# A change to a kernel

A Trainium2 kernel in raw Bass. Each change is traced through the code before it is run; then its result is given, and at the end why.

## The inputs

From the reference program:

~~~python
kernel_name = 'mk_gnn_resnorm_d2_gnn_r32_b40e53'
~~~

The reference program's inputs, by name, type and shape:

~~~text
x: float32 [1250, 512]
src: int32 [20000]
dst: int32 [20000]
edge_attr_32: float32 [20000, 32]
edge_attr_4: float32 [20000, 4]
L0_gnn_W: float32 [512, 512]
L0_gnn_b: float32 [512]
L0_gnn_a: float32 [1024, 1]
L1_gnn_W_pre0: float32 [128, 128]
L1_gnn_b_pre0: float32 [128]
L1_gnn_W_pre1: float32 [128, 128]
L1_gnn_W_nd0: float32 [128, 128]
L1_gnn_b_nd0: float32 [128]
L1_gnn_W_nd1: float32 [128, 128]
L1_gnn_W_g1: float32 [256, 256]
L1_gnn_b_g1: float32 [256]
L1_gnn_W_g2: float32 [256, 256]
L1_gnn_b_g2: float32 [256]
L1_gnn_W_f1: float32 [32, 32]
L1_gnn_W_f2: float32 [32, 512]
L1_gnn_W_s1: float32 [384, 32]
L1_gnn_W_s2: float32 [32, 512]
L1_gnn_W_o0: float32 [128, 128]
L1_gnn_b_o0: float32 [128]
L1_gnn_W_o1: float32 [128, 128]
~~~

## The kernel

This version passes the check below. Parts that the changes do not touch are left out, as marked.

~~~python
import numpy as np
import concourse.bass as bass
from concourse import mybir
from contextlib import ExitStack
F32 = mybir.dt.float32
F32R = mybir.dt.float32r
I32 = mybir.dt.int32
ALU = mybir.AluOpType
ACT = mybir.ActivationFunctionType
AX = mybir.AxisListType
N, D, E = 1250, 512, 20000
MUL, HID, EA, SH = 128, 32, 32, 4
P = 128
NB = -(-N // P)
NPAD = NB * P
LASTN = N - (NB - 1) * P
EP = 125
EC = E // EP
GE = 2 * P
NG = (E + NB * (GE - 1)) // GE
NT = 2 * NG
ROW = EA + SH + 2
IL, JD = EA, EA + SH + 1
XT = D + 2
TC, ONE = D, D + 1
TW = D + 3 * MUL
R = 4
U = 8
assert NG % U == 0 and U % R == 0
# ... lines 30 to 33 left out
def build(nc, x, src, dst, edge_rows, W, b, a, W_pre0, b_pre0, W_pre1, W_nd0, b_nd0, W_nd1, W_g1, b_g1,
          W_g2, b_g2, W_f1, W_f2, W_s1, W_s2, W_o0, b_o0, W_o1, out):
    ctx = ExitStack()
    with ctx:
        def sb(name, shape, dt=F32, scope=ctx):
            return scope.enter_context(nc.sbuf_tensor(name, shape, dt))
        def sem(name):
            return ctx.enter_context(nc.semaphore(name))
        def after(eng, s_, count):
            if not (isinstance(count, int) and count <= 0):
                eng.wait_ge(s_, count)
# ... lines 45 to 59 left out
        bnd_bc = sb("bnd_bc", [P, MUL])
        bo_bc = sb("bo_bc", [P, MUL])
# ... lines 62 to 72 left out
        ws1 = sb("ws1", [P, 3, HID])
        ws1ab = sb("ws1ab", [P, HID])
        ws1c = sb("ws1c", [P, HID])
        w2 = sb("w2", [P, D])
        gblk = sb("gblk", [P, NG], I32)
        ring = sb("ring", [P, max(R * 2 * TW, U * 2 * XT)])
        er = ring[0:EP, 0:EC * ROW].rearrange("p (c w) -> p c w", w=ROW)
        xg = ring[:, 0:U * 2 * XT].rearrange("p (r k w) -> p r k w", r=U, k=2)
        xj = ring[:, 0:R * 2 * TW].rearrange("p (r k w) -> p r k w", r=R, k=2)
        ed = sb("ed", [P, U, 2, ROW])
        xt = sb("xt", [P, NB, D])
        s_bc = sb("s_bc", [P, NB, P])
# ... lines 85 to 91 stand in the diff
        si = sb("si", [EP, 2, EC], I32, scope=sorting)
        blk_i = sb("blk_i", [EP, EC], I32, scope=sorting)
        loc_i = sb("loc_i", [EP, EC], I32, scope=sorting)
        blk = sb("blk", [EP, EC], scope=sorting)
        oh10 = sb("oh10", [EP, NB, EC], scope=sorting)
        inc = sb("inc", [EP, NB, EC], scope=sorting)
        prev = sb("prev", [EP, NB], scope=sorting)
        rowtot = sb("rowtot", [EP, NB], scope=sorting)
# ... lines 100 to 126 left out
        ps = ctx.enter_context(nc.psum_tensor("ps", [P, 8, 512], F32))
# ... lines 128 to 152 left out
        with nc.Block() as block:
            @block.sync
            def _(sp):
                sp.dma_start(si[:, 0, :], src.rearrange("(p c) -> p c", p=EP)).then_inc(in_e, 16)
                sp.dma_start(si[:, 1, :], dst.rearrange("(p c) -> p c", p=EP)).then_inc(in_e, 16)
                sp.dma_start(er, edge_rows.rearrange("(p c) w -> p c w", p=EP)).then_inc(in_er, 16)
                sp.wait_ge(fill_ready, 1)
                sd = slots_d.rearrange("(p t) w -> p t w", p=P)
                for c in range(NT // 22):
                    sp.dma_start(sd[:, 22 * c:22 * c + 22, :], fill[:, :, :]).then_inc(filled, 16)
                sp.wait_ge(consts, 1)
                sp.dma_start(xt[:, 0:NB - 1, :], x[0:(NB - 1) * P, :].rearrange("(b p) n -> p b n", p=P)).then_inc(in_x, 16)
                sp.dma_start(xt[0:LASTN, NB - 1, :], x[(NB - 1) * P:N, :]).then_inc(in_x, 16)
                sp.wait_ge(filled, 16 * (NT // 22))
            @block.scalar
            def _(act):
# ... lines 169 to 172 left out
                for q in range(4):
                    act.dma_start(wf_diag[EA * q:EA * q + EA, HID * q:HID * q + HID], W_f1).then_inc(in_f, 16)
                act.preload_act_table_set("natural_log_exp_and_others")
            @block.gpsimd
            def _(g):
# ... lines 178 to 191 left out
                g.memset(fill[:, :, IL], -1.0).then_inc(fill_ready, 1)
# ... lines 193 to 200 left out
            def _(v):
# ... lines 202 to 209 left out
                link(v, v.tensor_tensor_scan(inc[:, :, :].rearrange("p b c -> p (b c)"),
                                             ones[0:EP, 0:1].to_broadcast([EP, NB * EC]),
                                             oh10[:, :, :].rearrange("p b c -> p (b c)"), 0.0, ALU.mult, ALU.add))
                link(v, v.memset(prev[:, 0:1], 0.0))
                link(v, v.tensor_copy(prev[:, 1:NB], inc[:, 0:NB - 1, EC - 1]))
                link(v, v.tensor_tensor(rowtot[:, :], inc[:, :, EC - 1], prev[:, :], ALU.subtract))
                v.sem_inc(rowtot_ready, 1)
                v.wait_ge(base_ready, 1)
                link(v, v.tensor_scalar(ngi[:, :], ps[:, 5, 0:NB], float(GE - 1), None, ALU.add))
                link(v, v.tensor_scalar(ngi[:, :], ngi[:, :], 8, None, ALU.arith_shift_right))
                link(v, v.tensor_copy(ngf[:, :], ngi[:, :]))
                link(v, v.tensor_tensor_scan(ngincl[:, :], ones10[:, :], ngf[:, :], 0.0, ALU.mult, ALU.add))
                link(v, v.tensor_tensor(start[:, :], ngincl[:, :], ngf[:, :], ALU.subtract))
                link(v, v.tensor_scalar(off[:, :], start[:, :], float(GE), -1.0, ALU.mult, ALU.add))
                link(v, v.tensor_tensor(off[0:EP, :], off[0:EP, :], ps[0:EP, 6, 0:NB], ALU.add))
                link(v, v.tensor_tensor(off[0:EP, :], off[0:EP, :], prev[:, :], ALU.subtract))
                link(v, v.tensor_tensor(inc[:, :, :], inc[:, :, :], off[0:EP, :].unsqueeze(2).to_broadcast([EP, NB, EC]), ALU.add))
                link(v, v.tensor_tensor(inc[:, :, :], inc[:, :, :], oh10[:, :, :], ALU.mult))
                link(v, v.tensor_reduce(slot[:, :], inc[:, :, :].rearrange("p b c -> p c b"), AX.X, ALU.add))
# ... lines 229 to 231 left out
                link(v, v.scalar_tensor_tensor(rowpos[:, :], slot_p[:, :], float(NT), slot_t[:, :], ALU.mult, ALU.add))
                v.wait_ge(in_er, 16)
                v.tensor_copy(er[:, :, IL], loc_i[:, :])
# ... lines 235 to 277 left out
        with nc.Block() as block:
            @block.vector
            def _(v):
                def rows(b, h):
                    cols = bass.ds(b * NS, NS)
# ... lines 283 to 286 left out
                    v.scalar_tensor_tensor(stage[:, h, :, 0:EA], ps[0:EP, 6, :].rearrange("p (c n) -> p c n", n=EA), 0.0,
                                           lf.rearrange("p (c n) -> p c n", n=EA), ALU.max, ALU.add).then_inc(hf_used, 1)
                    v.wait_ge(hf_used, b + 1)
                    v.sem_inc(staged, 1)
                def attention():
                    link(v, v.tensor_scalar(cnt[:, :], iota[:, 0:NG], start[:, 1:2], None, ALU.is_ge))
                    for q in range(2, NB):
                        link(v, v.scalar_tensor_tensor(cnt[:, :], iota[:, 0:NG], start[:, q:q + 1], cnt[:, :], ALU.is_ge, ALU.add))
                    link(v, v.tensor_copy(gblk[:, :], cnt[:, :]))
                    v.wait_ge(in_a, 48)
                    for c in range(4):
                        for h in range(2):
                            link(v, v.scalar_tensor_tensor(junk[:, :], W_sb[:, c, :], 1.0, a_bc[:, h, :], ALU.mult, ALU.mult,
                                                           accum_out=wa[:, c, h:h + 1]))
                    for h in range(2):
                        link(v, v.scalar_tensor_tensor(junk[:, :], b_bc[:, :], 1.0, a_bc[:, h, :], ALU.mult, ALU.mult,
                                                       accum_out=score0[:, h:h + 1]))
                    v.sem_inc(wa_ready, 1)
                def scores():
                    v.wait_ge(wabc_ready, 2)
                    v.wait_ge(in_x, 32)
                    for q in range(NB):
                        for h in range(2):
                            link(v, v.scalar_tensor_tensor(junk[:, :], xt[:, q, :], 1.0, wa_bc[:, h, :], ALU.mult, ALU.mult,
                                                           accum_out=score[:, h, q:q + 1]))
                    for h in range(2):
                        link(v, v.tensor_scalar(score[:, h, :], score[:, h, :], score0[:, h:h + 1], None, ALU.add))
                    v.sem_inc(score_ready, 1)
                    v.memset(xrow[:, ONE:ONE + 1], 1.0)
                    v.wait_ge(in_w, 16 * NLOADS)
                    v.tensor_tensor(ws1ab[:, :], ws1[:, 0, :], ws1[:, 1, :], ALU.add)
                    v.tensor_scalar(ws1c[:, :], ws1[:, 2, :], 1.0 / 3.0, None, ALU.mult)
                    v.tensor_scalar(w2[2 * HID:P, 3 * P:D], w2[2 * HID:P, 3 * P:D], 1.0 / 3.0 ** 0.5, None, ALU.mult)
                def embed(q):
# ... lines 321 to 323 left out
                    v.tensor_scalar(xrow[:, TC:TC + 1], score[:, 1, bass.ds(q, 1)], 1.0, None, ALU.mult).then_inc(xt_ready, 1)
                batches(v, rows, attention, scores, embed)
            @block.gpsimd
            def _(g):
                with g.Fori(0, EC // (2 * NS)) as i:
                    for h in range(2):
                        g.wait_ge(staged, i * 2 + (h + 1))
                        g.sem_inc(issue, 1)
# ... lines 332 to 337 left out
            def _(act):
                def hidden_f(b, h):
                    after(act, att_turned, b)
                    act.sem_inc(issue_a, 1)
                    act.activation(att.rearrange("p (c n) -> p c n", n=EA), er[:, bass.ds(b * NS, NS), 0:EA], ACT.Copy).then_inc(att_ready, 1)
# ... lines 343 to 376 left out
                def embed(q):
                    after(act, xs_turned, q)
                    act.sem_inc(issue_a, 1)
                    act.activation(xs, xt[:, bass.ds(q, 1), :].rearrange("p b n -> p (b n)"), ACT.Copy).then_inc(xs_ready, 1)
# ... lines 381 to 385 left out
            def _(pe):
                pe.wait_ge(in_f, 64)
                def hidden_f(b, h):
                    pe.wait_ge(att_ready, b + 1)
                    after(pe, attT_ready, b)
                    for q in range(4):
                        mm = pe.transpose(ps[:, 5, EP * q:EP * q + EP], att[:, P * q:P * q + P], ident[0:EP, 0:EP])
                    mm.then_inc(att_turned, 1)
                    pe.wait_ge(attT_ready, b + 1)
                    after(pe, hf_used, b)
                    for q in range(4):
                        mm = pe.matmul(ps[0:EP, 6, P * q:P * q + P], attT[:, EP * q:EP * q + EP], wf_diag, start=True, stop=True)
                    mm.then_inc(hf_ready, 1)
                def attention():
                    pe.wait_ge(wa_ready, 1)
                    for h in range(2):
                        for c in range(4):
                            mm = pe.matmul(ps[:, h, P * c:P * c + P], wa[:, c, h:h + 1].to_broadcast([P, P]), ident[:, :],
                                           start=True, stop=True)
                    mm.then_inc(wabc_ready, 1)
                def scores():
                    pe.wait_ge(score_ready, 1)
                    for q in range(NB):
                        mm = pe.matmul(ps[:, 2 + q // 4, P * (q % 4):P * (q % 4) + P],
                                       score[:, 0, q:q + 1].to_broadcast([P, P]), ident[:, :], start=True, stop=True)
                    mm.then_inc(sbc_ready, 1)
                def embed(q):
                    pe.wait_ge(xs_ready, q + 1)
                    after(pe, xsT_ready, q)
                    for c in range(4):
                        mm = pe.transpose(ps[:, 7, P * c:P * c + P], xs[:, P * c:P * c + P], ident[:, :])
                    mm.then_inc(xs_turned, 1)
# ... lines 418 to 420 left out
                    for c in range(4):
                        mm = pe.matmul(ps[:, 0, :], xsT[:, P * c:P * c + P], W_sb[:, c, :], start=(c == 0), stop=(c == 3))
                    mm.then_inc(xw_ready, 1)
                batches(pe, hidden_f, attention, scores, embed)
            @block.sync
            def _(sp):
                with sp.Fori(0, NB) as q:
                    sp.wait_ge(xt_ready, q + 1)
                    sp.dma_start(xt_d[bass.ds(q * P, P), :], xrow).then_inc(xt_out, 16)
                sp.wait_ge(xt_out, 16 * NB)
# ... lines 431 to 435 left out
        srow = sb("srow", [P, R, P], scope=sweep1)
        sv = sb("sv", [P, R, 2], scope=sweep1)
        z = sb("z", [P, R, 2], scope=sweep1)
        zl = sb("zl", [P, R, 2], scope=sweep1)
        ev = sb("ev", [P, R, 2], scope=sweep1)
        aw = sb("aw", [P, R, 2, P], scope=sweep1)
        ft = sb("ft", [2 * ROW, U, P], scope=sweep1)
        ed_in = [sem(f"ed_in{c}") for c in range(U)]
        xg_in = [sem(f"xg_in{c}") for c in range(U)]
# ... lines 445 to 455 left out
        ft_out = [sem(f"ft_out{c}") for c in range(U)]
        psFT = ps[0:2 * ROW, 4, 0:P]
        def pipelined(eng, *stages, count=NG, turn=U, ring=R):
            last = max(lag for lag, _ in stages)
            peel = turn * max(-(-last // turn), 1)
            for i in range(peel):
                for lag, step in stages:
                    if i >= lag:
                        step(i - lag, (i - lag) % turn, (i - lag) // ring + 1)
            with eng.Fori(0, (count - peel) // turn) as j:
                for i in range(turn):
                    for lag, step in stages:
                        g0 = peel + i - lag
                        step(j * turn + g0, g0 % turn, j * (turn // ring) + (g0 // ring + 1))
            for i in range(count, count + last):
                for lag, step in stages:
                    if i - lag < count:
                        step(i - lag, (i - lag) % turn, (i - lag) // ring + 1)
        def pairs(eng, *stages):
            pipelined(eng, *((lag, lambda q, c, n, step=step: step(q)) for lag, step in stages), count=NB // 2, turn=1, ring=1)
        def first(g, m):
            return isinstance(g, int) and g < m
        with nc.Block() as block:
            @block.sync
            def _(sp):
                def load(g, c, n):
                    if not first(g, U):
                        sp.wait_ge(a_done, g - (U - 1))
                        sp.wait_ge(ft_turned, g - (U - 1))
                    sp.dma_start(ed[:, c, :, :], sd2[:, bass.ds(g * 2, 2), :]).then_inc(ed_in[c], 16)
                def keep_turned(g, c, n):
                    sp.wait_ge(ft_ready, g + 1)
                    sp.dma_start(f_d[bass.ds(g * (2 * ROW), 2 * ROW), :], ft[:, c, :]).then_inc(ft_out[c], 16)
                pipelined(sp, (0, load), (U - 1, keep_turned), ring=U)
                for c in range(U):
                    sp.wait_ge(ft_out[c], NG // U * 16)
            @block.gpsimd
            def _(gp):
                def gather(g, c, n):
                    if not first(g, U):
                        gp.wait_ge(row_done, g - (U - 1))
                        gp.sem_inc(issue1, 1)
                    gp.wait_ge(ed_in[c], n * 16)
                    gp.sem_inc(issue1, 1)
                    for k in range(2):
                        gp.indirect_dma_start(xg[:, c, k, :], None, xt_d[:, :],
                                              bass.IndirectOffsetOnAxis(ap=ed[:, c, k, JD:JD + 1].bitcast(I32), axis=0))\
                          .then_inc(xg_in[c], 16)
                pipelined(gp, (0, gather), ring=U)
            @block.vector
            def _(v):
                def source_scores(g, c, n):
                    r = c % R
                    v.wait_ge(ed_in[c], n * 16)
                    v.wait_ge(srow_ready, g + 1)
                    for k in range(2):
                        ins = v.scalar_tensor_tensor(junk2[:, k, :], iota[:, :], ed[:, c, k, IL:IL + 1], srow[:, r, :],
                                                     ALU.is_equal, ALU.mult, accum_out=sv[:, r, k:k + 1])
                    ins.then_inc(s_done, 1)
                def add_target(g, c, n):
                    r = c % R
                    v.wait_ge(s_done, g + 1)
                    v.wait_ge(xg_in[c], n * 32)
                    v.tensor_tensor(z[:, r, :], sv[:, r, :], xg[:, c, :, TC], ALU.add).then_inc(z_done, 1)
                def leaky(g, c, n):
                    r = c % R
                    v.wait_ge(z_done, g + 1)
                    v.scalar_tensor_tensor(zl[:, r, :], z[:, r, :], SLOPE, z[:, r, :], ALU.mult, ALU.max).then_inc(zl_done, 1)
                def weighted_rows(g, c, n):
                    r = c % R
                    v.wait_ge(e_done, g + 1)
                    for k in range(2):
                        ins = v.tensor_scalar(aw[:, r, k, :], iota[:, :], ed[:, c, k, IL:IL + 1], ev[:, r, k:k + 1],
                                              ALU.is_equal, ALU.mult)
                    ins.then_inc(a_done, 1)
                def accumulate(g, c, n):
                    r = c % R
                    blk_r = v.value_load(gblk[0:1, bass.ds(g, 1)], min_val=0, max_val=NB - 1)
# ... lines 534 to 537 left out
                    dst_ = acc[:, bass.ds(blk_r, 1), :].rearrange("p b n -> p (b n)")
                    v.tensor_tensor(dst_, dst_, ps[:, 2 * u:2 * u + 2, :].rearrange("p b n -> p (b n)")[:, 0:D + 1],
                                    ALU.add).then_inc(acc_done, 1)
                pipelined(v, (0, source_scores), (1, weighted_rows), (0, add_target), (2, accumulate), (0, leaky), ring=U)
            @block.scalar
            def _(act):
                def exponential(g, c, n):
                    r = c % R
                    act.wait_ge(zl_done, g + 1)
                    act.activation(ev[:, r, :], zl[:, r, :], ACT.Exp).then_inc(e_done, 1)
                def block_scores(g, c, n):
                    r = c % R
                    after(act, s_done, g - (R - 1))
                    blk_r = act.value_load(gblk[0:1, bass.ds(g, 1)], min_val=0, max_val=NB - 1)
                    act.activation(srow[:, r, :], s_bc[:, bass.ds(blk_r, 1), :].rearrange("p b n -> p (b n)"), ACT.Copy).then_inc(srow_ready, 1)
                def turned_out(g, c, n):
                    act.wait_ge(ft_turned, g + 1)
                    if not first(g, U):
                        act.wait_ge(ft_out[c], n * 16 - 16)
                    act.activation(ft[:, c, :], psFT, ACT.Copy).then_inc(ft_ready, 1)
                pipelined(act, (0, block_scores), (1, exponential), (1, turned_out), ring=U)
            @block.tensor
            def _(pe):
                def row_sums(g, c, n):
                    r = c % R
# ... lines 563 to 566 left out
                    for k in range(2):
                        pe.matmul(ps[:, 2 * u, :], aw[:, r, k, :], xg[:, c, k, 0:D], start=(k == 0), stop=(k == 1))
                        mm = pe.matmul(ps[:, 2 * u + 1, 0:1], aw[:, r, k, :], xg[:, c, k, ONE:ONE + 1],
                                       start=(k == 0), stop=(k == 1))
                    mm.then_inc(row_done, 1)
                def turn_features(g, c, n):
                    pe.wait_ge(ed_in[c], n * 16)
                    after(pe, ft_ready, g)
                    pe.transpose(psFT, ed[:, c, :, :].rearrange("p k w -> p (k w)"), ident[:, :]).then_inc(ft_turned, 1)
                pipelined(pe, (0, turn_features), (0, row_sums), ring=U)
# ... lines 577 to 585 left out
        xT = sb("xT", [P, 4, GE], scope=nodes)
        sq = sb("sq", [P, 3, GE], scope=nodes)
        n1T = sb("n1T", [P, GE], scope=nodes)
        p0T = sb("p0T", [P, GE], scope=nodes)
        hT = sb("hT", [P, 2, GE], scope=nodes)
        gT = sb("gT", [P, 2, GE], scope=nodes)
        xgT = sb("xgT", [P, 3, GE], scope=nodes)
# ... lines 593 to 597 left out
        mv_ready = sem("mv_ready")
        sd_ready = sem("sd_ready")
        rstd_ready = sem("rstd_ready")
        x1_ready = sem("x1_ready")
        x1_copied = sem("x1_copied")
        xtr_ready = sem("xtr_ready")
        xT_ready = sem("xT_ready")
        sq_ready = sem("sq_ready")
# ... lines 606 to 611 stand in the diff
        hT_ready = sem("hT_ready")
        part_ready = sem("part_ready")
        P0_ready = sem("P0_ready")
        g_ready = sem("g_ready")
        gT_ready = sem("gT_ready")
        xg_ready = sem("xg_ready")
        xn_ready = sem("xn_ready")
        row_ready = sem("row_ready")
        self_ready = sem("self_ready")
        tab_out = sem("tab_out")
        psX, psP0, psG, psN, psP1 = ps[:, 0:2, :], ps[:, 2, :], ps[:, 3, :], ps[:, 4:6, :], ps[:, 6:8, 0:3 * MUL]
        with nc.Block() as block:
            @block.vector
            def _(v):
                def residual(q):
                    v.tensor_scalar(rcp[:, 0, :], acc[:, bass.ds(q * 2, 2), D], 1.0, None, ALU.mult).then_inc(rcp_ready, 1)
# ... lines 628 to 631 left out
                    for k in range(2):
                        ins = v.scalar_tensor_tensor(hb[:, k, :], acc[:, bass.ds(q * 2 + k, 1), 0:D].rearrange("p b n -> p (b n)"),
                                                     rcp[:, 1, k:k + 1], xt[:, bass.ds(q * 2 + k, 1), :].rearrange("p b n -> p (b n)"),
                                                     ALU.mult, ALU.add)
                    ins.then_inc(hb_ready, 1)
                    v.wait_ge(hb_ready, q + 1)
                    v.sem_inc(issue3, 1)
# ... lines 639 to 642 left out
                    v.sem_inc(issue3, 1)
# ... lines 644 to 646 left out
                def norm(q):
# ... lines 648 to 652 left out
                    for k in range(2):
                        ins = v.tensor_scalar(x1c[:, k, :], hb[:, k, :], mv[:, k, 0:1], rstd[:, k:k + 1], ALU.subtract, ALU.mult)
                    ins.then_inc(x1_ready, 1)
                def squares(q):
                    v.wait_ge(xT_ready, q + 1)
                    after(v, n1_ready, q)
                    v.tensor_tensor(sq[:, :, :], xT[:, 1:4, :], xT[:, 1:4, :], ALU.mult).then_inc(sq_ready, 1)
                    v.wait_ge(sq_ready, q * 3 + 1)
                    v.tensor_tensor(sq[:, 0, :], sq[:, 0, :], sq[:, 1, :], ALU.add).then_inc(sq_ready, 1)
                    v.wait_ge(sq_ready, q * 3 + 2)
                    v.tensor_tensor(sq[:, 0, :], sq[:, 0, :], sq[:, 2, :], ALU.add).then_inc(sq_ready, 1)
# ... lines 664 to 670 stand in the diff
                    v.tensor_tensor(xgT[:, :, :], xT[:, 1:4, :], gT[:, 1, :].unsqueeze(1).to_broadcast([P, 3, GE]), ALU.mult).then_inc(xg_ready, 1)
                def table_row(q):
                    v.wait_ge(xn_ready, q + 1)
                    v.wait_ge(p1_copied, q + 1)
                    after(v, tab_out, q * 16)
                    after(v, self_ready, q)
                    v.tensor_copy(tabrow[:, :, P:D], psN[:, :, P:D])
                    v.tensor_tensor(tabrow[:, :, 0:P], psN[:, :, 0:P], bnd_bc[:, :].unsqueeze(1).to_broadcast([P, 2, P]), ALU.add).then_inc(row_ready, 1)
                pairs(v, (1, squares), (2, table_row), (1, keep_p1), (0, residual), (0, norm), (1, gated))
            @block.scalar
            def _(act):
# ... lines 682 to 691 left out
                def p0_out(q):
                    act.wait_ge(pre_ready, q + 1)
                    act.activation(p0T[:, :], psP0[:, 0:GE], ACT.Identity, bias=bpre[:, 0:1]).then_inc(p0T_ready, 1)
                def p1_out(q):
                    act.wait_ge(p1_kept, q + 1)
                    after(act, tab_out, q * 16)
                    act.activation(tabrow[:, :, D:TW], psP1, ACT.Copy).then_inc(p1_copied, 1)
                def gate_hidden(q):
                    act.wait_ge(u_ready, q + 1)
                    for h in range(2):
                        ins = act.activation(hT[:, h, :], psG[:, GE * h:GE * h + GE], ACT.Silu, bias=bg1[:, h:h + 1])
                    ins.then_inc(hT_ready, 1)
                def part_out(q):
                    act.wait_ge(part_ready, q + 1)
                    act.activation(P0[:, bass.ds(q * 2, 2), :], psP0[:, GE:GE + 2 * HID].rearrange("p (k n) -> p k n", k=2), ACT.Copy).then_inc(P0_ready, 1)
                def gate_out(q):
                    act.wait_ge(g_ready, q + 1)
                    for h in range(2):
                        ins = act.activation(gT[:, h, :], psG[:, GE * h:GE * h + GE], ACT.Identity, bias=bg2[:, h:h + 1])
                    ins.then_inc(gT_ready, 1)
                def keep_self(q):
                    act.wait_ge(row_ready, q + 1)
                    act.activation(selfx[:, bass.ds(q * 2, 2), :], tabrow[:, :, 0:D], ACT.Copy).then_inc(self_ready, 1)
# ... lines 715 to 717 left out
            def _(pe):
                def turn_x(q):
                    pe.wait_ge(x1_ready, q + 1)
                    after(pe, xT_ready, q)
                    for c in range(4):
                        for k in range(2):
                            s_ = x1c[:, k, 0:P] if c == 0 else x1c[:, k, P + c - 1:D:3]
                            mm = pe.transpose(psX[:, c // 2, GE * (c % 2) + P * k:GE * (c % 2) + P * k + P], s_, ident[:, :])
                    mm.then_inc(xtr_ready, 1)
                def pre(q):
# ... lines 728 to 730 left out
                    pe.matmul(psP0[:, 0:GE], wpre0[:, :], xT[:, 0, :], start=True, stop=True)
                    for k in range(2):
                        for c in range(3):
                            mm = pe.matmul(psP1[:, k, P * c:P * c + P], xT[:, 1 + c, P * k:P * k + P], wpre1[:, :], start=True, stop=True)
                    mm.then_inc(pre_ready, 1)
                def gate1(q):
                    pe.wait_ge(n1_ready, q + 1)
                    after(pe, gT_ready, q)
                    for h in range(2):
                        pe.matmul(psG[:, GE * h:GE * h + GE], wg1[:, 0, P * h:P * h + P], xT[:, 0, :], start=True, stop=False)
                        mm = pe.matmul(psG[:, GE * h:GE * h + GE], wg1[:, 1, P * h:P * h + P], n1T[:, :], start=False, stop=True)
                    mm.then_inc(u_ready, 1)
                def part(q):
                    pe.wait_ge(p0T_ready, q + 1)
                    for k in range(2):
                        mm = pe.matmul(psP0[:, GE + HID * k:GE + HID * k + HID], p0T[:, P * k:P * k + P], ws1ab[:, :],
                                       start=True, stop=True)
                    mm.then_inc(part_ready, 1)
                def gate2(q):
                    pe.wait_ge(hT_ready, q + 1)
                    for h in range(2):
                        for c in range(2):
                            mm = pe.matmul(psG[:, GE * h:GE * h + GE], wg2[:, c, P * h:P * h + P], hT[:, c, :], start=(c == 0), stop=(c == 1))
                    mm.then_inc(g_ready, 1)
                def new_x(q):
                    pe.wait_ge(xg_ready, q + 1)
                    after(pe, row_ready, q)
                    for k in range(2):
                        pe.matmul(psN[:, k, 0:P], gT[:, 0, P * k:P * k + P], wnd0[:, :], start=True, stop=True)
                        for c in range(3):
                            mm = pe.matmul(psN[:, k, P * (c + 1):P * (c + 2)], xgT[:, c, P * k:P * k + P], wnd1[:, :], start=True, stop=True)
                    mm.then_inc(xn_ready, 1)
                pairs(pe, (1, pre), (1, gate1), (1, part), (1, gate2), (0, turn_x), (1, new_x))
            @block.sync
            def _(sp):
                def row_out(q):
                    sp.wait_ge(row_ready, q + 1)
                    sp.dma_start(tab_d[bass.ds(q * GE, GE), :].rearrange("(k p) w -> p k w", p=P), tabrow[:, :, :]).then_inc(tab_out, 16)
                pairs(sp, (0, row_out))
                sp.wait_ge(tab_out, 16 * (NB // 2))
            @block.gpsimd
            def _(gp):
                def keep_x1(q):
                    gp.wait_ge(x1_ready, q + 1)
                    gp.tensor_copy(x1[:, bass.ds(q * 2, 2), :], x1c[:, :, :]).then_inc(x1_copied, 1)
                pairs(gp, (0, keep_x1))
                gp.wait_ge(hb_ready, NB // 2)
                gp.memset(acc[:, :, :], 0.0)
        nodes.close()
        sweep2 = ExitStack()
        ilb = sb("ilb", [P, U, GE], scope=sweep2)
# ... lines 782 to 795 stand in the diff
        oh_ready = sem("oh_ready")
        ohT_ready = sem("ohT_ready")
        oh_sh_ready = sem("oh_sh_ready")
        pi_ready = sem("pi_ready")
        prod_ready = sem("prod_ready")
        ip_ready = sem("ip_ready")
        ipT_ready = sem("ipT_ready")
        p0c_ready = sem("p0c_ready")
        hid_ready = sem("hid_ready")
        abs_done = sem("abs_done")
        exp_done = sem("exp_done")
        ln_done = sem("ln_done")
# ... lines 808 to 816 stand in the diff
        psB, psI, psH = ps[:, 0:2, 0:3 * MUL], ps[:, 2, 0:GE], ps[0:2 * HID, 2, GE:GE + P]
        psS, psF, psA = ps[:, 3:5, :], ps[:, 5:7, :], ps[:, 7, :]
        with nc.Block() as block:
            @block.sync
            def _(sp):
                def load(g, c, n):
                    if not first(g, U):
                        sp.wait_ge(f_ready, g - (U - 1))
                        sp.wait_ge(oh_sh_ready, g - (U - 1))
                    sp.dma_start(ed[:, c, :, :], sd2[:, bass.ds(g * 2, 2), :]).then_inc(ed2[c], 16)
                    turned = f_d[bass.ds(g * (2 * ROW), 2 * ROW), :].rearrange("(k w) e -> k w e", k=2)
                    sp.dma_start(ilb[:, c, :].rearrange("p (k e) -> p k e", k=2), turned[:, IL, :].partition_broadcast(P)).then_inc(ed2[c], 16)
                    for k in range(2):
                        sp.dma_start(hcat[HID * (k + 2):HID * (k + 3), c, :], turned[k, 0:EA, :]).then_inc(ed2[c], 16)
                pipelined(sp, (0, load), ring=U)
            @block.gpsimd
            def _(gp):
                def gather(g, c, n):
                    r = c % R
                    gp.wait_ge(ed2[c], n * 64)
                    gp.sem_inc(issue2, 1)
# ... lines 838 to 857 stand in the diff
                    pe.wait_ge(prod_ready, g + 1)
                    after(pe, sp_done, g)
                    after(pe, ipT_ready, g)
                    for k in range(2):
                        for m in range(3):
                            mm = pe.matmul(psI[:, P * k:P * k + P], prod[:, k, P * m:P * m + P], ident[:, :], is_transpose=True,
                                           start=(m == 0), stop=(m == 2))
                    mm.then_inc(ip_ready, 1)
                def sums(k):
                    def step(g, c, n):
# ... lines 868 to 881 stand in the diff
                def hidden(g, c, n):
                    u = c % 2
# ... lines 884 to 892 stand in the diff
                    blk_r = pe.value_load(gblk[0:1, bass.ds(g, 1)], min_val=0, max_val=NB - 1)
# ... lines 894 to 901 stand in the diff
                    pe.wait_ge(sp_done, g + 1)
                    after(pe, s_copied, g)
                    after(pe, msg_ready, g)
                    for q in range(4):
# ... lines 906 to 912 stand in the diff
                    def step(g, c, n):
                        u = c % 2
                        act.wait_ge(oh_ready, g + 1)
                        after(act, sum_ready, g - 1)
                        for k, m in which:
                            ins = act.activation(ohs[:, u, k, m, :], oh[:, u, k, :], ACT.Copy, scale=ed[:, c, k, IL + 1 + m:IL + 2 + m])
                        if which[-1] == (1, 3):
                            ins.then_inc(oh_sh_ready, 1)
                    return step
                def inner_out(g, c, n):
                    act.wait_ge(ip_ready, g + 1)
                    after(act, hid_ready, g)
                    act.activation(ipT[:, :], psI, ACT.Copy).then_inc(ipT_ready, 1)
                def log_part(g, c, n):
                    act.wait_ge(hid_ready, g + 1)
                    after(act, sp_done, g)
                    act.activation(lx[:, :], psH, ACT.Abs).then_inc(abs_done, 1)
# ... lines 930 to 932 left out
                    act.activation(lx[:, :], lx[:, :], ACT.Ln, scale=0.5, bias=half[0:2 * HID, 0:1]).then_inc(ln_done, 1)
                def node_part(g, c, n):
                    u = c % 2
                    blk_r = act.value_load(gblk[0:1, bass.ds(g, 1)], min_val=0, max_val=NB - 1)
                    after(act, hid_ready, g - 1)
                    act.activation(P0c[:, u, :], P0[:, bass.ds(blk_r, 1), :].rearrange("p b n -> p (b n)"), ACT.Copy).then_inc(p0c_ready, 1)
                def factor_out(g, c, n):
                    act.wait_ge(f_ready, g + 1)
                    after(act, w_done, g)
                    for k in range(2):
# ... lines 943 to 950 stand in the diff
                    r = c % R
                    v.wait_ge(xj_in[c], n * 32)
                    v.wait_ge(pi_ready, g + 1)
                    after(v, ip_ready, g)
                    v.tensor_tensor(prod[:, :, :], psB, xj[:, r, :, D:TW], ALU.mult).then_inc(prod_ready, 1)
                def softplus(g, c, n):
                    v.wait_ge(ln_done, g + 1)
# ... lines 958 to 976 stand in the diff
                    after(v, acc2_done, g)
                    dst_ = acc[:, bass.ds(blk_r, 1), 0:D].rearrange("p b n -> p (b n)")
                    v.tensor_tensor(dst_, dst_, psA, ALU.add).then_inc(acc2_done, 1)
                def one_hot(g, c, n):
                    u = c % 2
                    v.wait_ge(ed2[c], n * 64)
                    after(v, oh_sh_ready, g - 1)
                    after(v, sum_ready, g - 1)
                    for k in range(2):
                        v.tensor_scalar(oh[:, u, k, :], iota[:, :], ed[:, c, k, IL:IL + 1], None, ALU.is_equal)
                        ins = v.tensor_scalar(ohs[:, u, k, 0, :], iota[:, :], ed[:, c, k, IL:IL + 1], ed[:, c, k, IL + 1:IL + 2],
                                              ALU.is_equal, ALU.mult)
                    ins.then_inc(oh_ready, 1)
                def turned_one_hot(g, c, n):
                    u = c % 2
# ... lines 992 to 999 stand in the diff
        hb = sb("hb2", [P, 2, D])
        stats = sb("stats2", [P, 2, 6])
        mv = sb("mv2", [P, 2, 2])
        sd_ = sb("sd2_", [P, 2])
        rstd = sb("rstd2", [P, 2])
        outrow = sb("outrow", [P, 2, D])
        oa_ready = sem("oa_ready")
# ... lines 1007 to 1018 left out
        with nc.Block() as block:
            @block.vector
            def _(v):
                def residuals(q):
                    two = bass.ds(q * 2, 2)
                    after(v, orow_ready, q)
                    v.scalar_tensor_tensor(hb[:, :, 0:P], x1[:, two, 0:P], 2.0, bo_bc[:, :].unsqueeze(1).to_broadcast([P, 2, P]),
                                           ALU.mult, ALU.add)
                    v.tensor_scalar(hb[:, :, P:D], x1[:, two, P:D], 2.0, None, ALU.mult).then_inc(ores_ready, 1)
                def add_layer(q):
                    v.wait_ge(ores_ready, q + 1)
                    v.wait_ge(ow_ready, q + 1)
                    v.tensor_tensor(hb[:, :, 0:P], hb[:, :, 0:P], psO[:, :, 0:P], ALU.add)
                    for k in range(2):
                        rows = hb[:, k, P:D].rearrange("p (n m) -> p n m", m=3)
                        ins = v.tensor_tensor(rows, rows, psO[:, k, P:D].rearrange("p (m n) -> p n m", m=3), ALU.add)
                    ins.then_inc(oh_done, 1)
                    v.wait_ge(oh_done, q + 1)
                    v.sem_inc(issue3, 1)
# ... lines 1038 to 1041 left out
                    v.sem_inc(issue3, 1)
# ... lines 1043 to 1045 left out
                def norm(q):
# ... lines 1047 to 1050 left out
                    for k in range(2):
                        ins = v.tensor_scalar(outrow[:, k, :], hb[:, k, :], mv[:, k, 0:1], rstd[:, k:k + 1], ALU.subtract, ALU.mult)
# ... lines 1053 to 1065 left out
            def _(gp):
                def with_self(q):
                    two = bass.ds(q * 2, 2)
                    after(gp, oaT_ready, q)
                    gp.tensor_tensor(ya[:, :, :], acc[:, two, 0:D], selfx[:, two, :], ALU.add).then_inc(oa_ready, 1)
                pairs(gp, (0, with_self))
            @block.tensor
            def _(pe):
                def turn_sums(q):
                    pe.wait_ge(oa_ready, q + 1)
                    after(pe, oT_ready, q)
                    for k in range(2):
                        for c in range(4):
                            mm = pe.transpose(psY[:, k, P * c:P * c + P], ya[:, k, P * c:P * c + P], ident[:, :])
                    mm.then_inc(oaT_ready, 1)
                def layer(q):
                    pe.wait_ge(oT_ready, q + 1)
                    after(pe, oh_done, q)
                    for k in range(2):
                        for c in range(4):
                            mm = pe.matmul(psO[:, k, P * c:P * c + P], yT[:, k, P * c:P * c + P],
                                           (wo1 if c else wo0)[:, :], start=True, stop=True)
                    mm.then_inc(ow_ready, 1)
                pairs(pe, (0, turn_sums), (0, layer))
            @block.sync
            def _(sp):
                def row_out(q):
                    sp.wait_ge(orow_ready, q + 1)
                    sp.dma_start(out[bass.ds(q * GE, GE), :].rearrange("(k p) w -> p k w", p=P), outrow[:, :, :]).then_inc(out_done, 16)
                pairs(sp, (0, row_out))
                sp.wait_ge(out_done, 16 * (NB // 2))
# ... lines 1097 to 1116 left out
~~~

## The check

Each version is built for the chip and then run in the instruction-level simulator with its race detector on. The run must end, and the outputs must be finite and agree with the reference within bounds. A version can fail by a data race, a semaphore race, a deadlock, NaN or inf, wrong values, a read of memory that it has not written, or a refusal by the build. The simulator fills memory that was never written with NaN and refuses most reads of bytes that still belong to an earlier tile. The race detector takes semaphore waits and drains, with what follows from them, as order. Queue order serves between TensorE's matmuls and transposes, except in the row-tile case below; on another engine it does not order a compute instruction's write after an earlier compute instruction's read, whatever the distance. It also counts as data races, when nothing orders them, two engines on one PSUM bank and 32-partition quadrant, reads included; two matmuls from different row tiles of one tiling mode into one bank and quadrant; and two Pool instructions in which different Q7 cores both read or both write the same 16 partitions, the cores being counted from each operand's start partition. A wait on an engine's compute instruction covers its earlier compute instructions. Most reads of SBUF or PSUM bytes last written under another tensor's name are refused, padding included.

## Change 1, to the kernel above

~~~diff
--- before.py
+++ after.py
@@ -85,7 +85,8 @@
         acc = sb("acc", [P, NB, D + 1])
         x1 = sb("x1", [P, NB, D])
         selfx = xt
-        p1 = sb("p1", [P, NB, 3 * MUL])
+        p1h = sb("p1h", [P, NB, 3 * MUL], F32R)
+        p1l = sb("p1l", [P, NB, 3 * MUL], F32R)
         P0 = sb("P0", [P, NB, HID])
         sorting = ExitStack()
         a_bc = sb("a_bc", [P, 2, D], scope=sorting)
@@ -606,6 +607,7 @@
         n1_ready = sem("n1_ready")
         pre_ready = sem("pre_ready")
         p0T_ready = sem("p0T_ready")
+        p1_split = sem("p1_split")
         p1_kept = sem("p1_kept")
         p1_copied = sem("p1_copied")
         u_ready = sem("u_ready")
@@ -664,7 +666,9 @@
                 def keep_p1(q):
                     two = bass.ds(q * 2, 2)
                     v.wait_ge(pre_ready, q + 1)
-                    v.tensor_copy(p1[:, two, :], psP1).then_inc(p1_kept, 1)
+                    v.tensor_scalar(p1h[:, two, :], psP1, 1.0, None, ALU.mult).then_inc(p1_split, 1)
+                    v.wait_ge(p1_split, q + 1)
+                    v.tensor_tensor(p1l[:, two, :], psP1, p1h[:, two, :].bitcast(F32), ALU.subtract).then_inc(p1_kept, 1)
                 def gated(q):
                     v.wait_ge(gT_ready, q + 1)
                     after(v, xn_ready, q)
@@ -782,14 +786,14 @@
         hcat = sb("hcat", [P, U, P], scope=sweep2)
         oh = sb("oh", [P, 2, 2, P], scope=sweep2)
         ohs = sb("ohs", [P, 2, 2, SH, P], scope=sweep2)
-        ohT = sb("ohT", [P, 2, GE], scope=sweep2)
+        ohT = sb("ohT", [P, 2, GE], F32R, scope=sweep2)
         P0c = sb("P0c", [P, 2, HID], scope=sweep2)
         prod = sb("prod", [P, 2, 3 * MUL], scope=sweep2)
         ipT = sb("ipT", [P, GE], scope=sweep2)
         lx = sb("lx", [2 * HID, P], scope=sweep2)
         S_sb = sb("S_sb", [P, 2, D], scope=sweep2)
-        w4 = sb("w4", [P, 2, P], scope=sweep2)
-        mm_sb = sb("mm_sb", [P, 2, 2, 2 * D], scope=sweep2)
+        dot = sb("dot", [P, 2, 2, 3, P], scope=sweep2)
+        mm_sb = sb("mm_sb", [P, 2, 2, D + 2 * P], scope=sweep2)
         ed2 = [sem(f"ed2_{c}") for c in range(U)]
         xj_in = [sem(f"xj_in{c}") for c in range(U)]
         issue2 = sem("issue2")
@@ -808,9 +812,10 @@
         sp_done = sem("sp_done")
         f_ready = sem("f_ready")
         s_copied = sem("s_copied")
-        w4_done = sem("w4_done")
+        dot_mul = sem("dot_mul")
+        dot_add = sem("dot_add")
         w_done = sem("w_done")
-        c_done = sem("c_done")
+        dot_ready = sem("dot_ready")
         msg_ready = sem("msg_ready")
         sum_ready = sem("sum_ready")
         acc2_done = sem("acc2_done")
@@ -838,20 +843,21 @@
                     if not first(g, R):
                         gp.wait_ge(msg_ready, g - (R - 1))
                         gp.sem_inc(issue2, 1)
-                        gp.wait_ge(c_done, g - (R - 1))
-                        gp.sem_inc(issue2, 1)
                     for k in range(2):
                         gp.indirect_dma_start(xj[:, r, k, :], None, tab_d[:, :],
                                               bass.IndirectOffsetOnAxis(ap=ed[:, c, k, JD:JD + 1].bitcast(I32), axis=0))\
                           .then_inc(xj_in[c], 16)
-                def inner_messages(g, c, n):
+                def dots(g, c, n):
                     r, u = c % R, c % 2
-                    gp.wait_ge(w4_done, g + 1)
-                    after(gp, sum_ready, g - 1)
-                    gp.tensor_tensor(mm_sb[:, u, :, D:D + 3 * P].rearrange("p k (m n) -> p k m n", m=3),
-                                     xj[:, r, :, P:D].rearrange("p k (m n) -> p k m n", m=3),
-                                     w4[:, :, :].unsqueeze(2).to_broadcast([P, 2, 3, P]), ALU.mult).then_inc(c_done, 1)
-                pipelined(gp, (3, inner_messages), (0, gather), ring=U)
+                    gp.wait_ge(xj_in[c], n * 32)
+                    after(gp, msg_ready, g - 1)
+                    gp.tensor_tensor(dot[:, u, :, :, :], xj[:, r, :, P:D].rearrange("p k (m n) -> p k m n", m=3),
+                                     ed[:, c, :, IL + 2:IL + 5].unsqueeze(3).to_broadcast([P, 2, 3, P]), ALU.mult).then_inc(dot_mul, 1)
+                    gp.wait_ge(dot_mul, g + 1)
+                    gp.tensor_tensor(dot[:, u, :, 0, :], dot[:, u, :, 0, :], dot[:, u, :, 1, :], ALU.add).then_inc(dot_add, 1)
+                    gp.wait_ge(dot_add, g + 1)
+                    gp.tensor_tensor(dot[:, u, :, 0, :], dot[:, u, :, 0, :], dot[:, u, :, 2, :], ALU.add).then_inc(dot_ready, 1)
+                pipelined(gp, (0, gather), (2, dots), ring=U)
             @block.tensor
             def _(pe):
                 def inner(g, c, n):
@@ -868,14 +874,13 @@
                         u = c % 2
                         if k == 0:
                             pe.wait_ge(msg_ready, g + 1)
-                            pe.wait_ge(c_done, g + 1)
                             pe.wait_ge(oh_sh_ready, g + 1)
                             after(pe, acc2_done, g)
                         pe.matmul(psA, ohs[:, u, k, 0, :], mm_sb[:, u, k, 0:D], start=(k == 0), stop=False)
                         for m in range(3):
-                            rows = mm_sb[:, u, k, D + P * m:2 * D].rearrange("p (s n) -> p s n", n=P)[:, ::3 - m, :]
-                            to = psA.rearrange("p (s n) -> p s n", n=P)[:, 0:m + 2:m + 1, :]
-                            mm = pe.matmul(to, ohs[:, u, k, m + 1, :], rows, start=False, stop=(k == 1 and m == 2))
+                            pe.matmul(psA[:, P * (m + 1):P * (m + 2)], ohs[:, u, k, m + 1, :], mm_sb[:, u, k, D:D + P],
+                                      start=False, stop=False)
+                        mm = pe.matmul(psA[:, 0:P], oh[:, u, k, :], mm_sb[:, u, k, D + P:D + 2 * P], start=False, stop=(k == 1))
                         if k == 1:
                             mm.then_inc(sum_ready, 1)
                     return step
@@ -884,9 +889,10 @@
                     pe.wait_ge(ipT_ready, g + 1)
                     pe.wait_ge(p0c_ready, g + 1)
                     for k in range(2):
-                        to = psH[HID * k:HID * k + HID, :]
-                        pe.matmul(to, ws1c[:, :], ipT[:, P * k:P * k + P], start=True, stop=False)
-                        mm = pe.matmul(to, P0c[:, u, :], ohT[:, u, P * k:P * k + P], start=False, stop=True)
+                        pe.matmul(psH[HID * k:HID * k + HID, :], ws1c[:, :], ipT[:, P * k:P * k + P], start=True, stop=False)
+                    for k in range(2):
+                        mm = pe.matmul(psH[HID * k:HID * k + HID, :], P0c[:, u, :], ohT[:, u, P * k:P * k + P].bitcast(F32),
+                                       start=False, stop=True)
                     mm.then_inc(hid_ready, 1)
                 def sources(g, c, n):
                     u = c % 2
@@ -894,8 +900,10 @@
                     pe.wait_ge(ohT_ready, g + 1)
                     after(pe, prod_ready, g)
                     for k in range(2):
-                        mm = pe.matmul(psB[:, k, :], ohT[:, u, P * k:P * k + P],
-                                       p1[:, bass.ds(blk_r, 1), :].rearrange("p b n -> p (b n)"), start=True, stop=True)
+                        for part, tab in enumerate((p1h, p1l)):
+                            mm = pe.matmul(psB[:, k, :], ohT[:, u, P * k:P * k + P],
+                                           tab[:, bass.ds(blk_r, 1), :].rearrange("p b n -> p (b n)"),
+                                           start=(part == 0), stop=(part == 1))
                     mm.then_inc(pi_ready, 1)
                 def factors(g, c, n):
                     pe.wait_ge(ed2[c], n * 64)
@@ -906,7 +914,7 @@
                         rows = slice(HID * q, HID * q + HID)
                         mm = pe.matmul((psS if q < 2 else psF)[:, q % 2, :], hcat[rows, c, :], w2[rows, :], start=True, stop=True)
                     mm.then_inc(f_ready, 1)
-                pipelined(pe, (2, inner), (4, sums(1)), (2, hidden), (1, sources), (2, factors), (3, sums(0)), ring=U)
+                pipelined(pe, (2, inner), (4, sums(0)), (2, hidden), (4, sums(1)), (1, sources), (2, factors), ring=U)
             @block.scalar
             def _(act):
                 def scaled_rows(*which):
@@ -943,8 +951,8 @@
                         ins = act.activation(S_sb[:, k, :], psS[:, k, :], ACT.Copy)
                     ins.then_inc(s_copied, 1)
                 act.preload_act_table_set("natural_log_exp_and_others")
-                pipelined(act, (3, scaled_rows((0, 1), (0, 2))), (2, inner_out), (3, scaled_rows((0, 3), (1, 1), (1, 2))),
-                          (2, log_part), (3, scaled_rows((1, 3))), (1, node_part), (2, factor_out), ring=U)
+                pipelined(act, (3, factor_out), (2, inner_out), (3, scaled_rows((0, 1), (0, 2))), (1, node_part), (2, log_part),
+                          (3, scaled_rows((0, 3), (1, 1), (1, 2), (1, 3))), ring=U)
             @block.vector
             def _(v):
                 def products(g, c, n):
@@ -958,19 +966,19 @@
                     v.scalar_tensor_tensor(hcat[0:2 * HID, c, :], psH, 0.0, lx[:, :], ALU.max, ALU.add).then_inc(sp_done, 1)
                 def weights(g, c, n):
                     v.wait_ge(s_copied, g + 1)
-                    after(v, c_done, g)
-                    v.tensor_tensor(w4[:, :, :], S_sb[:, :, 3 * P:D], psF[:, :, 3 * P:D], ALU.mult).then_inc(w4_done, 1)
-                    v.tensor_tensor(psF[:, :, 0:3 * P], S_sb[:, :, 0:3 * P], psF[:, :, 0:3 * P], ALU.mult).then_inc(w_done, 1)
+                    v.tensor_tensor(psF, S_sb[:, :, :], psF, ALU.mult).then_inc(w_done, 1)
                 def messages(g, c, n):
                     r, u = c % R, c % 2
                     v.wait_ge(w_done, g + 1)
                     after(v, sum_ready, g - 1)
-                    v.tensor_tensor(mm_sb[:, u, :, :].rearrange("p k (s n) -> p k s n", n=P)[:, :, 0:8:7, :],
+                    v.tensor_tensor(mm_sb[:, u, :, 0:D + P].rearrange("p k (s n) -> p k s n", n=P)[:, :, 0:5:4, :],
                                     psF[:, :, 0:2 * P].rearrange("p k (s n) -> p k s n", n=P),
                                     xj[:, r, :, 0:P].unsqueeze(2).to_broadcast([P, 2, 2, P]), ALU.mult)
                     v.tensor_tensor(mm_sb[:, u, :, P:D].rearrange("p k (m n) -> p k m n", m=3),
                                     psF[:, :, 2 * P:3 * P].unsqueeze(2).to_broadcast([P, 2, 3, P]),
-                                    xj[:, r, :, P:D].rearrange("p k (m n) -> p k m n", m=3), ALU.mult).then_inc(msg_ready, 1)
+                                    xj[:, r, :, P:D].rearrange("p k (m n) -> p k m n", m=3), ALU.mult)
+                    v.wait_ge(dot_ready, g + 1)
+                    v.tensor_tensor(mm_sb[:, u, :, D + P:D + 2 * P], psF[:, :, 3 * P:D], dot[:, u, :, 0, :], ALU.mult).then_inc(msg_ready, 1)
                 def accumulate(g, c, n):
                     blk_r = v.value_load(gblk[0:1, bass.ds(g, 1)], min_val=0, max_val=NB - 1)
                     v.wait_ge(sum_ready, g + 1)
@@ -992,8 +1000,8 @@
                     v.wait_ge(ed2[c], n * 64)
                     after(v, hid_ready, g - 1)
                     v.tensor_scalar(ohT[:, u, :], ilb[:, c, :], pcol[:, 0:1], None, ALU.is_equal).then_inc(ohT_ready, 1)
-                pipelined(v, (3, weights), (4, accumulate), (3, messages), (2, softplus), (1, products), (2, one_hot),
-                          (0, turned_one_hot), ring=U)
+                pipelined(v, (3, one_hot), (3, weights), (3, messages), (2, softplus), (4, accumulate), (0, turned_one_hot),
+                          (1, products), ring=U)
         sweep2.close()
         ya = sb("ya2", [P, 2, D])
         yT = sb("yT2", [P, 2, D])
~~~

### Trace

1. Hunks in order.
- Allocation: `p1` [P,10,384] becomes `p1h` and `p1l`, both F32R (+15360 B per partition).
- New semaphore `p1_split`. `keep_p1` splits psP1 (banks 6-7) into a high part and a residual.
- Sweep 2 buffers: `ohT` becomes F32R, `w4` goes, `dot` [P,2,2,3,P] arrives, `mm_sb` rows shrink from 1024 to 768.
- Semaphores: `w4_done` and `c_done` go; `dot_mul`, `dot_add` and `dot_ready` arrive.
- Pool: `inner_messages` is replaced by `dots`, which reads `xj` and `ed`. The gather loses its `c_done` wait.
- PE: `sums` has new operands, `hidden` is split into two loops, `sources` accumulates two parts, and the stage order changes.
- ACT: stage order changes.
- DVE: `weights` becomes one product, `messages` gains a third, and the stage order changes.

2. Space. Sweep 2 changes by +6144 (dot) -1024 (w4) -4096 (mm_sb) = +1024 B; the persistent part grows by 15360 B. Several allocations are left out, so a total cannot be formed.

3. `keep_p1`: is the residual read ordered? `tensor_scalar(...).then_inc(p1_split, 1)` runs once per q, and `v.wait_ge(p1_split, q + 1)` precedes the subtraction. That subtraction has one PSUM input and one SBUF input, which VectorE may take. `p1_kept` sits on the second instruction, after both PSUM reads. Closed.

4. `sources`: both operands are F32R, with N=384 inside one bank. For each k, part 0 starts and part 1 stops; k selects bank 0 or 1. `after(pe, prod_ready, g)` protects psB. `hidden` reads `ohT` through `.bitcast(F32)`, which keeps the tensor's name. Its groups write partitions 0-31 and 32-63, so the two open groups lie in different quadrants. The Trainium skill's PSUM page states that groups in different quadrants of one bank are independent. Closed.

5. `sums`: the first matmul covers all of psA with start only at k=0, and every later one adds into written columns. `mm_sb[..., D:D+P]` comes from the strided view `0:5:4` (blocks 0 and 4 of five), block 5 from the dot product, blocks 1-3 from the middle product. All six blocks are written. `msg_ready` is on the last DVE product, so the removed `c_done` wait is replaced. The new read of `oh` is protected in `one_hot` by `after(v, sum_ready, g - 1)`, which covers sums(g-2), the previous user of slot u.

6. Deadlock, iteration i.
- ACT factor_out(i-3) needs PE factors(i-3) from iteration i-1.
- DVE weights(i-3) needs that copy; messages(i-3) needs dots(i-3), which Pool ran in its iteration i-1.
- PE inner(i-2) needs products from DVE iteration i-1; hidden(i-2) needs inner_out(i-2), second on ACT.
- softplus(i-2) needs log_part(i-2), which needs hidden(i-2).
- accumulate(i-4) needs sums1(i-4), after hidden on PE.
- turned_one_hot(i) needs hidden(i-2); products(i-1) needs sources(i-1), which precedes factors on PE.
- factors(i-2) needs softplus(i-2) and messages(i-3), both ahead of products on DVE.

No cycle appears.

7. `dot` slots: dots(g) waits `msg_ready` at g-1, meaning messages(g-2), the last reader of slot u. The two adds each wait for their predecessor on Pool. All operands are in SBUF and start at partition 0, so each core keeps its own partitions.

8. `xj` slots: gather(g) waits `msg_ready` at g-3, meaning messages(g-4). That instruction followed `v.wait_ge(dot_ready, g + 1)`, so Pool's read of the old slot is covered too.

9. `ed` slots: who holds a slot until Pool has read it? `dots` now reads `ed[:, c, :, IL + 2:IL + 5]` on Pool. The overwriting DMA is `load(g)`, into the same slot as group g-8, after `sp.wait_ge(f_ready, g - (U - 1))` and `sp.wait_ge(oh_sh_ready, g - (U - 1))`. For g=8 both thresholds are 1: factors(0) and the last scaled row of group 0. No wait on `dot_mul`, `dot_ready` or `msg_ready` stands there.

10. Does either wait imply the first instruction of dots(0) transitively? Its completion is seen by Pool's own wait on `dot_mul`, and through `dot_ready` by messages(0).
- factors(0) waits `sp_done` 1 (softplus(0), DVE iteration 2). messages(0) runs in DVE iteration 3. Its `after(pe, msg_ready, g)` is empty for g=0.
- The scaled rows with (1,3) for group 0 run at ACT iteration 3. They wait `oh_ready` 1, from one_hot(0). The new DVE order begins iteration 3 with one_hot(0), before weights(0) and messages(0), so that wait does not cover messages(0).
- Earlier in that ACT iteration, factor_out(0) needs f_ready 1, node_part(2) needs hid_ready 1, and log_part(1) needs hidden(1) and softplus(0).
- hidden(1) rests on inner(1), hence products(1), hence gather(1).

11. Could Pool's program order supply it through a later gather? dots(0) runs in Pool iteration 2 after gather(2); only gather(3) follows the waits on `dot_mul` and `dot_add`. The first reader of gather(3)'s data is in dots(3) or products(3), at DVE iteration 4. Nothing in step 10 rests on `xj_in` of group 3. So load(8) may overwrite `ed[:, 0, :, :]` while dots(0) still reads it.

12. Middle trip, g=80. load(80) needs factors(72) and the scaled rows of 72. factors(72) waits `msg_ready` at 72, which is messages(71) and so dots(71). The scaled rows of 72 cover DVE up to one_hot(72), with messages(71) earlier. dots(72), the reader of the slot, is one group beyond. The last loads, up to g = NG-1, have the same gap of one group. The older readers stay covered: one_hot by `oh_ready`, scaled rows by `oh_sh_ready`, the gather's index read by `xj_in`, `products` and the chain up to `f_ready`.

13. Weighing. Deadlock, operand and accumulation suspicions closed on printed lines; space remains unsummed. The certain fault is the missing order between Pool's new read of `ed` and the sync queue's reload of that slot. It exists on every schedule in the ordering graph, even where timing would keep the two apart. The forecast is a data race, on `ed`, first at load(8) against dots(0).

Verdict before the run: it fails with a data race (chance of passing: 7 in 100).

### Result

The version failed with a data race.

~~~text
RaceCondition: Single-core race (core 0)
WRITE(ed) without proper synchronization with prior op READ(ed) which is Pool instruction #371, but this WRITE is only synchronized with Pool instructions through #364. The current op is SDMA packets on HWDGE queue of SP (qSPDynamicHW) engines 0,1,2,3,4,5,6,7,8,9,10,11,12,13,14,15 (#236 on engine 0).
Prior Instruction I-3363 :  PL TensorTensor wait:S[xj_in0]>=32 out=[dt.float32@dot_set:[[1536, 128], [1, 768]]] in=[dt.float32@ring_set+128:[[8224, 128], [896, 2], [1, 384]], dt.float32@ed_set+34:[[608, 128], [38, 2], [1, 3], [0, 128]]] op=AluOpType.mult  update:S[dot_mul]++1
Current Instruction I-3108 :  SP DMACopy out=[dt.float32@ed_set:[[608, 128], [1, 76]], R64[SP_bcreg0_lo:SP_bcreg0_hi]] in=[dt.float32@slots_d_set:R[SP_tmp_3106][[6688, 128], [1, 76]], R64[SP_bcreg0_lo:SP_bcreg0_hi]] queue=qSPDynamicHW mode=Copy oob_is_err=True cce_op=AluOpType.bypass single_packet=False ant_dge_precooked=True  update:S[ed2_0]+=16
~~~

## Trying a fix

Steps 9 to 12 found this. The prior READ(ed), Pool #371, is the multiply in `dots` carrying `update:S[dot_mul]++1`; the current WRITE is sync's `ed` reload, covered only through Pool #364. The reload must await `dot_mul` for group g-8, the count of exactly that read.

~~~diff
--- before.py
+++ after.py
@@ -828,4 +828,5 @@
                     if not first(g, U):
                         sp.wait_ge(f_ready, g - (U - 1))
+                        sp.wait_ge(dot_mul, g - (U - 1))
                         sp.wait_ge(oh_sh_ready, g - (U - 1))
                     sp.dma_start(ed[:, c, :, :], sd2[:, bass.ds(g * 2, 2), :]).then_inc(ed2[c], 16)
~~~

At g=8 the wait asks for one `dot_mul`, the multiply of `dots(0)`; later loads keep the distance of eight groups. Each further increment follows Pool's own wait on the previous one, so it is ordered. `dots(g-8)` needs only older loads, hence no cycle, and no space is added. What remains is a fault hidden behind this race, perhaps in the reordered stages or in the F32R values. Chance of passing: 86 in 100.

The patched version passed the check.

The run confirms that the wait closes the race and that no second fault stood behind it in this check; the patched version was not run on a chip. It cures the fault: `dot_mul` is raised by the reading multiply itself, and the count names the slot's previous group. Given up is the freedom of a reload to run ahead of that multiply. The sweep 1 `load` needs no such line, as `dots` exists in sweep 2 alone.

## Why change 1 failed

The deciding rule comes from the check's text and the Trainium skill's architecture page: engines are ordered only by semaphores, and unsynced access to the same memory is a real hazard. The two older `load` waits sufficed in the passing kernel, where Pool read `ed` only as gather indices; `xj_in`, `products` and the chain up to `f_ready` covered that read. A chip could read group 8's values in group 0; whether timing would show it is not run.

The trace in hindsight. The forecast was right. Steps 9 and 10 decided it: both thresholds are 1 at g=8, and neither wait reaches `dots(0)`. Step 12's recount holds: `load(80)` reaches `messages(71)`, hence `dots(71)`, one group short of `dots(72)`. Its label "Middle trip" is false: `NG` is 88 and eight groups are peeled, so `load(80)` opens the last of the loop's ten trips; the gap of one group is the same there.

Step 11 is false in "only gather(3) follows the waits on `dot_mul` and `dot_add`": every later gather follows them too. It is also false in placing `dots(3)` "at DVE iteration 4": `dots` is a Pool stage with lag 2, so `dots(3)` comes in Pool iteration 5; `products(3)` is in DVE iteration 4. Its conclusion stands.

Step 2's open space sum is settled, since the build got through, and the patched version's pass bears out step 6's finding of no cycle. Steps 6 and 10 pass through `log_part`, part of which is left out, so step 13's "closed on printed lines" says too much for the deadlock.

To carry over. When a change gives another engine a direct read of a ring slot, check that the DMA refilling the slot waits, itself or through a chain, on that read for the same group; a chain that stops at the previous group leaves a race.
